# A change to a kernel

A Trainium2 kernel in Tile. Each change is traced through the code before it is run; then its result is given, and at the end why.

## The inputs

From the reference program:

~~~python
kernel_name = 'mk_xattn_seq_d1_seqx_r4_95ed9b'
~~~

The reference program's inputs, by name, type and shape:

~~~text
x: float32 [4, 512, 512]
ctx_2048: float32 [4, 512, 512]
mask_BxS2_bf1: bool [4, 512]
L0_xattn_ln1_w: float32 [512]
L0_xattn_ln1_b: float32 [512]
L0_xattn_q_w: float32 [512, 512]
L0_xattn_q_b: float32 [512]
L0_xattn_k_w: float32 [512, 512]
L0_xattn_k_b: float32 [512]
L0_xattn_v_w: float32 [512, 512]
L0_xattn_v_b: float32 [512]
L0_xattn_cproj_w: float32 [512, 512]
L0_xattn_cproj_b: float32 [512]
L0_xattn_ln2_w: float32 [512]
L0_xattn_ln2_b: float32 [512]
L0_xattn_fc_w: float32 [512, 2048]
L0_xattn_fc_b: float32 [2048]
L0_xattn_proj_w: float32 [2048, 512]
L0_xattn_proj_b: float32 [512]
~~~

## The kernel

This version passes the check below.

~~~python
from contextlib import ExitStack
import numpy as np
import concourse.bass as bass
import concourse.tile as tile
from concourse import mybir
from concourse.bass import ts
from concourse.masks import make_identity
from concourse._compat import with_exitstack
F32 = mybir.dt.float32
U8 = mybir.dt.uint8
AF = mybir.ActivationFunctionType
ALU = mybir.AluOpType
PSUM = bass.MemoryType.PSUM
FMAX = float(np.finfo(np.float32).max)
EPS = 1e-5
P = 128
B, L, D, H = 4, 512, 512, 16
HD = D // H
INNER = 4 * D
NT = L // P
ND = D // P
NG = ND
HG = H // NG
NF = INNER // P
NQ = 4
FQ = NF // NQ
NI = P // HD
NW = B * NG
AHEAD = 3
SPLIT = 1
FIRST = 2
LAG = 4
IN_G = (1, 3, 5, 7)
IN_XE = (25, 27, 29, 31)
AT = {u: (u - 5) // 2 for u in (5, 7, 9, 11, 13, 15, 17, 19, 53, 55, 57, 59, 61, 63)}
BY_ACT = ((1, 1), (1, 2))
NORM_ACT = BY_ACT + ((2, 0),)
MW = 8
WARM = 9
PW = 2 * NT * HG * HD
LN1W, LN1B, QB, KB, LN2W, LN2B, FCB = 0, 4, 8, 12, 16, 20, 24
NVEC = 24 + NF
@with_exitstack
def xattn_block(ctx: ExitStack, tc: tile.TileContext, x, encT, mask, q_w, k_w, v_w, c_w, fc_w, p_w, vecs, rows, out):
    nc = tc.nc
    scale = float(np.float32(1.0) / np.sqrt(HD).astype(np.float32))
    def pools(stack, **bufs):
        return [stack.enter_context(tc.tile_pool(name=n, bufs=k)) for n, k in bufs.items()]
    const, keep, hids, tiles, small = pools(ctx, const=1, keep=1, hids=6, tiles=4, small=4)
    dram = ctx.enter_context(tc.tile_pool(name="dram", bufs=1, space=bass.MemoryType.DRAM))
    ps_acc = ctx.enter_context(tc.tile_pool(name="ps_acc", bufs=4, space=PSUM))
    att = ctx.enter_context(ExitStack())
    one, two, five = pools(att, one=1, two=2, five=5)
    ps_sc = att.enter_context(tc.tile_pool(name="ps_sc", bufs=1, space=PSUM))
    ctx.enter_context(tc.manual_schedule())
    ident = const.tile([P, P], F32, tag="ident", name="ident")
    vec = const.tile([P, NVEC], F32, tag="vec", name="vec")
    row = const.tile([P, 3, D], F32, tag="row", name="row")
    m8 = one.tile([P, L], U8, tag="m8", name="m8")
    nhalf = const.tile([P, NT], F32, tag="nhalf", name="nhalf")
    qb = const.tile([P, NG], F32, tag="qb", name="qb")
    wc = one.tile([P, ND, D], F32, tag="wc", name="wc")
    xe = one.tile([P, NI * (PW + 2 * HD)], F32, tag="xe", name="xe")
    gt = const.tile([P, NI * (PW + 2 * HD)], F32, tag="gt", name="gt")
    eT, xT = (xe[:, i * ND * L : (i + 1) * ND * L].rearrange("p (d l) -> p d l", d=ND) for i in range(2))
    gT = [gt[:, i * FQ * L : (i + 1) * FQ * L].rearrange("p (k l) -> p k l", k=FQ) for i in range(2)]
    pbt = const.tile([P, NF * D], F32, tag="pbt", name="pbt")
    ptt = const.tile([P, 3 * (NF // 2) * (D // 2)], F32, tag="ptt", name="ptt")
    pb = pbt.rearrange("p (c i n) -> p c i n", c=NF // 2, i=2)
    pt = ptt.rearrange("p (s c n) -> p s c n", s=3, c=NF // 2)
    ys = const.tile([P, 3, 2, L // 2], F32, tag="ys", name="ys")
    wsum = const.tile([P, 2, 3, 2, P], F32, tag="wsum", name="wsum")
    def k_q(w, i):
        n = w % 4 * 2 + i
        return pbt[:, n * D : (n + 1) * D]
    def mlp_w(n):
        n = n % MW + MW
        return pbt[:, n * D : (n + 1) * D]
    def score_tile():
        n = count[2] % 6
        count[2] += 1
        n = n // 2 * 4 + n % 2
        return ptt[:, n * D : (n + 1) * D]
    def score_pair():
        n = (count[2] - 1) % 6 // 2 * 4
        return ptt[:, n * D : (n + 2) * D]
    def kqv_w(w, i):
        n = 4 * i + 2 + w % 2
        return ptt[:, n * D : (n + 1) * D].rearrange("p (d f) -> p d f", d=ND)
    S = {}
    count = [0, 0, 0, 0, 0]
    Q = [nc.sync]
    def acc_tile(name):
        return ps_acc.tile([P, D], F32, tag="acc", name=name)
    def ln_stat(key, t, src):
        if t == 0:
            S["mv", key] = small.tile([P, NT, 2], F32, tag="mv", name=f"mv{key[0]}_{key[1]}")
        st = small.tile([P, 6], F32, tag="st", name=f"st{key[0]}_{key[1]}_{t}")
        nc.vector.bn_stats(st, src)
        nc.vector.bn_aggr(S["mv", key][:, t, :], st)
    def ln_rs(key):
        ve = small.tile([P, NT], F32, tag="ve", name=f"ve{key[0]}_{key[1]}")
        nc.gpsimd.tensor_scalar(ve, S["mv", key][:, :, 1], EPS, 1.0, ALU.add, ALU.mult)
        rs = small.tile([P, NT], F32, tag="rs", name=f"rs{key[0]}_{key[1]}")
        nc.gpsimd.tensor_tensor(rs, ve, nhalf, ALU.pow)
        S["rs", key] = rs
        if key in NORM_ACT:
            nm = small.tile([P, NT], F32, tag="nm", name=f"nm{key[0]}_{key[1]}")
            nc.gpsimd.tensor_tensor(nm, S["mv", key][:, :, 0], rs, ALU.mult)
            nc.gpsimd.tensor_scalar(nm, nm, -1.0, 0.0, ALU.mult, ALU.add)
            S["nm", key] = nm
    def ln_norm(key, t, dst, src):
        if key in NORM_ACT:
            nc.scalar.activation(
                dst, src, AF.Identity, bias=S["nm", key][:, t : t + 1], scale=S["rs", key][:, t : t + 1]
            )
            return
        nc.vector.tensor_scalar(
            dst, src, S["mv", key][:, t, 0:1], S["rs", key][:, t : t + 1], ALU.subtract, ALU.mult
        )
    def ln_turn(key, d, xn, dst):
        w, bi = (LN1W, LN1B) if key[0] == 1 else (LN2W, LN2B)
        tp = acc_tile(f"tp{key[0]}_{key[1]}_{d}")
        for t in range(NT):
            nc.tensor.transpose(tp[:, ts(t, P)], xn[t][:, ts(d, P)], ident)
        wd, bd = vec[:, w + d : w + d + 1], vec[:, bi + d : bi + d + 1]
        if d in (1, 2) and key not in BY_ACT:
            nc.vector.tensor_scalar(dst[:, d, :], tp, wd, bd, ALU.mult, ALU.add)
        else:
            nc.scalar.activation(dst[:, d, :], tp, AF.Identity, bias=bd, scale=wd)
    def queue(b):
        return Q[0] if b else nc.sync
    def load_enc(b):
        for d in range(ND):
            queue(b).dma_start(out=eT[:, d, :], in_=encT[b, ts(d, P), :])
    def load_x(b):
        S["xn", b] = [tiles.tile([P, D], F32, tag="xn", name=f"xn1_{b}_{t}") for t in range(NT)]
        for t in range(NT):
            queue(b).dma_start(out=S["xn", b][t], in_=x[b, ts(t, P), :])
    def ln1(b, part):
        xn = S["xn", b]
        for t in range(NT):
            if part == 2:
                ln_norm((1, b), t, xn[t], xn[t])
            elif t // 2 == part:
                ln_stat((1, b), t, xn[t])
        if part == 1:
            ln_rs((1, b))
    def ln1_turn(b, d):
        ln_turn((1, b), d, S["xn", b], xT)
    def load_mask(b, queue):
        queue.dma_start(out=m8, in_=mask[b : b + 1, :].broadcast_to([P, L]))
    def make_mb(b):
        mb = one.tile([P, L], F32, tag="mb", name=f"mb_{b}")
        nc.vector.tensor_scalar(mb, m8, 0.0, FMAX, ALU.is_equal, ALU.mult)
        if b + 1 < B:
            load_mask(b + 1, nc.gpsimd)
        S["mb", b] = mb
    def load_w(w, queue=None, names=("wk", "wq", "wv")):
        if w >= NW:
            return
        g = w % NG
        for i, (n, src) in enumerate((("wk", k_w), ("wq", q_w), ("wv", v_w))):
            if n in names:
                S[n, w] = kqv_w(w, i)
                (queue or Q[0]).dma_start(out=S[n, w], in_=src[:, g, :, :])
    def prep_k(w):
        b, g = divmod(w, NG)
        kT = k_q(w, 0)
        acc = acc_tile(f"acck_{w}")
        for d in range(ND):
            nc.tensor.matmul(acc, S["wk", w][:, d, :], eT[:, d, :], start=(d == 0), stop=(d == ND - 1))
        load_w(w + 2, names=("wk",))
        nc.scalar.activation(kT, acc, AF.Identity, bias=vec[:, KB + g : KB + g + 1], scale=1.0)
        S["kT", w] = kT
    def prep_q(w):
        b, g = divmod(w, NG)
        qT = k_q(w, 1)
        acc = acc_tile(f"accq_{w}")
        for d in range(ND):
            nc.tensor.matmul(acc, S["wq", w][:, d, :], xT[:, d, :], start=(d == 0), stop=(d == ND - 1))
        load_w(w + 2, names=("wq",))
        nc.scalar.activation(qT, acc, AF.Identity, bias=qb[:, g : g + 1], scale=-scale)
        S["qT", w] = qT
    def prep_v(w):
        b = w // NG
        v = five.tile([P, NT, P], F32, tag="v", name=f"v_{w}")
        acc = acc_tile(f"accv_{w}")
        for t in range(NT):
            for d in range(ND):
                nc.tensor.matmul(
                    acc[:, ts(t, P)], eT[:, d, ts(t, P)], S["wv", w][:, d, :],
                    start=(d == 0), stop=(d == ND - 1),
                )
        load_w(w + 2, names=("wv",))
        nc.scalar.copy(v, acc.rearrange("p (t f) -> p t f", t=NT))
        S["v", w] = v
        if w:
            v_bias(w)
    def v_bias(w):
        v, bias = S["v", w], row[:, 2, ts(w % NG, P)]
        nc.gpsimd.tensor_tensor(v, v, bias[:, None, :].broadcast_to([P, NT, P]), ALU.add)
    def scores(w, qt):
        if qt == 0:
            S["sums", w] = small.tile([P, NT, HG], F32, tag="sums", name=f"sums_{w}")
        qT, kT, sums = S["qT", w], S["kT", w], S["sums", w]
        sc = ps_sc.tile([P, HG, L], F32, tag="sc", name=f"sc_{w}_{qt}")
        for h in range(HG):
            r = slice(h * HD, (h + 1) * HD)
            nc.tensor.matmul(sc[:, h, :], qT[r, ts(qt, P)], kT[r, :], start=True, stop=True)
        for h in range(HG):
            s = score_tile()
            mn = small.tile([P, 1], F32, tag="mn", name=f"mn_{w}_{qt}_{h}")
            nc.vector.tensor_tensor_reduce(
                out=s, in0=sc[:, h, :], in1=S["mb", w // NG], scale=1.0, scalar=FMAX,
                op0=ALU.add, op1=ALU.min, accum_out=mn,
            )
            nc.scalar.activation(s, s, AF.Exp, bias=mn, scale=-1.0, accum_out=sums[:, qt, h : h + 1])
            if h % 2:
                S["ps", w, qt, h // 2] = score_pair()
    def turn(w, qt):
        half, q = divmod(qt, 2)
        if q == 0:
            S["tb", w, half] = two.tile([P, NI, PW + 2 * HD], F32, tag="tb", name=f"tb_{w}_{half}")
        tb = S["tb", w, half]
        tv = tb[:, :, :PW].rearrange("p j (a t h q) -> p a h t j q", a=2, t=NT, h=HG)
        two_heads = [(tv[:, q, 2 * k : 2 * k + 2], S["ps", w, qt, k]) for k in range(HG // 2)]
        for k in range(HG // 2 - q):
            nc.vector.transpose(*two_heads[k])
        if q == 0:
            return
        rs = small.tile([P, 2, HG], F32, tag="rsum", name=f"rsum_{w}_{half}")
        nc.vector.reciprocal(rs, S["sums", w][:, 2 * half : 2 * half + 2, :])
        rr = one.tile([P, 2, HG, HD], F32, tag="rr", name=f"rr_{w}_{half}")
        nc.scalar.copy(rr, rs[:, :, :, None].broadcast_to([P, 2, HG, HD]))
        nc.vector.transpose(*two_heads[-1])
        nc.vector.transpose(
            tb[:, :, PW:].rearrange("p j (a q) -> p a j q", a=2), rr.rearrange("p a h d -> p (a h d)")
        )
        waiting.append((w, half))
        if w < NW - 1 or half == 0:
            exchange()
    waiting, held = [], []
    def exchange():
        while waiting:
            w, half = waiting[0]
            if 2 * w + half not in IN_G + IN_XE:
                if held:
                    return
                held.append((w, half))
            waiting.pop(0)
            copies(w, half)
    def copies(w, half):
        tb = S["tb", w, half]
        pair = 2 * w + half
        if pair in IN_G or pair in IN_XE:
            pT = (gt if pair in IN_G else xe).rearrange("p (i n) -> p i n", i=NI)
        else:
            pT = one.tile([P, NI, PW + 2 * HD], F32, tag="pT", name=f"pT_{w}_{half}")
        for d in range(NI):
            for i in (0, 2, 1, 3):
                j = (i + d) % NI
                q = nc.scalar if w == NW - 1 and half and i % 2 else nc.sync
                q.dma_start(out=pT[ts(j, HD), i], in_=tb[ts(i, HD), j])
        S["pT", w, half] = pT
    def attend(w, half):
        b, g = divmod(w, NG)
        if g == 0 and half == 0:
            S["oT", b] = one.tile([P, NG, L], F32, tag="oT", name=f"oT_{b}")
        v, pT = S["v", w], S["pT", w, half]
        av = acc_tile(f"av_{w}_{half}")
        o = S["oT", b][:, g, ts(half, 2 * P)]
        shape, kw = "p (a i q) -> p a i q", dict(a=2, i=NI)
        pv = pT[:, :, :PW].rearrange("p i (a t h q) -> p t h a i q", a=2, t=NT, h=HG)
        p = [[pv[:, t, h] for h in range(HG)] for t in range(NT)]
        r = pT[:, :, PW:].rearrange("p i (a q) -> p a i q", a=2)
        for t in range(NT):
            for h in range(HG):
                nc.tensor.matmul(
                    av[ts(h, HD), : 2 * P].rearrange(shape, **kw), v[:, t, ts(h, HD)], p[t][h],
                    start=(t == 0), stop=(t == NT - 1),
                )
        o, a = o.rearrange(shape, **kw), av[:, : 2 * P].rearrange(shape, **kw)
        nc.vector.tensor_tensor(o, a, r, ALU.mult)
        if (w, half) in held:
            held.remove((w, half))
        exchange()
    def add_row(h, i):
        nc.gpsimd.tensor_tensor(h, h, row[:, i, :], ALU.add)
    def stays(b, t):
        return b == 0 or b == SPLIT and t < 2
    def load_h(b, *ts_):
        if ("xa", b) not in S:
            S["xa", b] = dram.tile([L, D], F32, tag=f"xa{b}", name=f"xa{b}")
        for t in ts_:
            if b == B - 1:
                S["h", b, t] = k_q(t // 2, t % 2)
            else:
                pool, tag = (hids, "hid") if stays(b, t) else (tiles, "xn")
                S["h", b, t] = pool.tile([P, D], F32, tag=tag, name=f"h_{b}_{t}")
            Q[0].dma_start(out=S["h", b, t], in_=x[b, ts(t, P), :])
            if stays(b, t):
                S["hid", b, t] = S["h", b, t]
    def c_bias(b):
        for t in range(NT):
            add_row(S["h", b, t], 0)
    def cproj(b, t):
        h = S["h", b, t]
        acc = acc_tile(f"accc_{b}_{t}")
        for g in range(NG):
            nc.tensor.matmul(acc, S["oT", b][:, g, ts(t, P)], wc[:, g, :], start=(g == 0), stop=(g == NG - 1))
        nc.vector.tensor_tensor(h, acc, h, ALU.add)
        if not stays(b, t):
            (nc.sync if b == B - 1 else nc.gpsimd).dma_start(out=S["xa", b][ts(t, P), :], in_=h)
    def load_xn(b):
        for t in range(NT):
            S["h", b, t] = tiles.tile([P, D], F32, tag="xn", name=f"hn_{b}_{t}")
            Q[0].dma_start(out=S["h", b, t], in_=S["xa", b][ts(t, P), :])
    def load_hid(b, ts_):
        for t in ts_:
            if ("hid", b, t) not in S:
                S["hid", b, t] = hids.tile([P, D], F32, tag="hid", name=f"hid_{b}_{t}")
            Q[0].dma_start(out=S["hid", b, t], in_=S["xa", b][ts(t, P), :])
        for t in ts_:
            add_row(S["hid", b, t], 1)
    def stat2(b, t):
        ln_stat((2, b), t, S["h", b, t])
    def norm2(b, t):
        h = S["h", b, t]
        y = tiles.tile([P, D], F32, tag="xn", name=f"xn2_{b}_{t}") if stays(b, t) else h
        S.setdefault(("yn", b), {})[t] = y
        ln_norm((2, b), t, y, h)
    def proj_bias(b):
        for t in range(NT):
            if stays(b, t):
                add_row(S["hid", b, t], 1)
    def ln2_turn(b, d):
        if d == 0:
            S["yT", b] = keep.tile([P, ND, L], F32, tag="yT", name=f"yT_{b}")
        ln_turn((2, b), d, S["yn", b], S["yT", b])
    weights, products = [], []
    for b in range(SPLIT + 1):
        steps = [("fc", 0), ("fc", 1), ("p", 0), ("fc", 2), ("p", 1), ("fc", 3), ("p", 2), ("p", 3)]
        for name, q in steps if b < SPLIT else [(n, q) for n, q in steps if q < FIRST]:
            for k in range(FQ):
                last = len(products) + (k if name == "fc" else NT - 1)
                weights.append((name, b, q * FQ + k, last))
            products += [(name, b, q, k) for k in range(FQ)]
    weights += [("p", SPLIT, FIRST * FQ + k, None) for k in range(MW)]
    def load_mlp():
        while count[0] < len(weights) and (count[0] < MW or weights[count[0] - MW][3] < count[1]):
            name, b, f, _ = weights[count[0]]
            w = mlp_w(count[0])
            if name == "fc":
                w = w.rearrange("p (d f) -> p d f", d=ND)
            Q[0].dma_start(out=w, in_=fc_w[:, f, :, :] if name == "fc" else p_w[ts(f, P), :])
            S[name + "w", b, f] = w
            count[0] += 1
    NP = NF // 2
    HL = L // 2
    def sub(o, x0, x1, engine=None):
        (engine or nc.vector).tensor_tensor(o, x0, x1, ALU.subtract)
    def add(engine, o, x0, x1):
        engine.tensor_tensor(o, x0, x1, ALU.add)
    def a_sums(a11, a12, a21, a22, s1, s2, s3, s4, engine=None):
        add(engine or nc.vector, s1, a21, a22)
        sub(s3, a11, a21, engine)
        sub(s2, s1, a11, engine)
        sub(s4, a12, s2, engine)
    def b_sums(b11, b12, b21, b22, t1, t2, t3, t4):
        sub(t1, b12, b11)
        sub(t2, b22, t1)
        sub(t3, b22, b12)
        sub(t4, b21, t2)
    def y_blocks(b):
        return [S["yT", b][:, 2 * k : 2 * k + 2, j * HL : (j + 1) * HL] for k in range(2) for j in range(2)]
    def y_sums(b):
        y11, y12, y21, y22 = y_blocks(b)
        e = nc.vector if b else nc.gpsimd
        sub(ys[:, 0], y12, y11)
        sub(ys[:, 1], y22, ys[:, 0])
        sub(y12, y22, y12, e)
        sub(ys[:, 2], y21, ys[:, 1], e)
    def acc_half(name):
        return acc_tile(name).rearrange("p (i l) -> p i l", i=2)
    def fc_seven(b, c, g, a, s, half):
        y11, t3, y21, y22 = y_blocks(b)
        t1, t2, t4 = (ys[:, i] for i in range(3))
        s1, s2, s3, s4 = s
        q1, q26 = (acc_half(f"{n}_{b}_{c}") for n in ("q1", "q26"))
        q57, q34 = (half(f"{n}_{b}_{c}") for n in ("q57", "q34"))
        p1 = small.tile([P, HL], F32, tag="p1", bufs=1, name=f"p1_{b}_{c}")
        g = g.rearrange("p i (j l) -> p (i j) l", j=2)
        def product(o, x, y):
            for k in range(2):
                nc.tensor.matmul(o, x[:, k], y[:, k], start=(k == 0), stop=(k == 1))
        product(q1[:, 0], a[0][:, 0:2], y11)
        nc.scalar.copy(p1, q1[:, 0])
        product(q26[:, 0], a[0][:, 2:4], y21)
        product(q26[:, 1], s2, t2)
        add(nc.vector, g[:, 0:4:3], q26, p1[:, None, :].broadcast_to([P, 2, HL]))
        product(q57[:, 1], s3, t3)
        product(q57[:, 0], s1, t1)
        u2 = g[:, 3:4]
        add(nc.vector, g[:, 1:3], q57, u2.broadcast_to([P, 2, HL]))
        add(nc.vector, g[:, 3], q57[:, 0], g[:, 2])
        product(q34[:, 0], s4, y22)
        product(q34[:, 1], a[1][:, 2:4], t4)
        add(nc.vector, g[:, 1:3], q34, g[:, 1:3])
        for i in range(2):
            f = 2 * c + i
            h = g[:, 2 * i : 2 * i + 2]
            nc.scalar.activation(h, h, AF.Gelu_apprx_tanh, bias=vec[:, FCB + f : FCB + f + 1], scale=1.0)
    fc_pairs = [(b, c) for b in range(SPLIT) for c in range(NP)]
    def raw_pair(b, c):
        return [S["fcw", b, 2 * c + i] for i in range(2)]
    def fc_sums():
        while count[3] < len(fc_pairs) and count[3] < count[4] + 2:
            b, c = fc_pairs[count[3]]
            if ("fcw", b, 2 * c + 1) not in S:
                return
            x, y = raw_pair(b, c)
            s = wsum[:, count[3] % 2]
            a_sums(x[:, :2], x[:, 2:], y[:, :2], y[:, 2:], s[:, 0], s[:, 1], y[:, :2], s[:, 2], nc.gpsimd)
            S["ws", b, c] = s[:, 0], s[:, 1], y[:, :2], s[:, 2]
            count[3] += 1
    def fc(b, f):
        q, k = divmod(f, FQ)
        acc = acc_tile(f"accf_{b}_{f}")
        for d in range(ND):
            nc.tensor.matmul(acc, S["fcw", b, f][:, d, :], S["yT", b][:, d, :], start=(d == 0), stop=(d == ND - 1))
        nc.scalar.activation(
            gT[q % 2][:, k, :], acc, AF.Gelu_apprx_tanh, bias=vec[:, FCB + f : FCB + f + 1], scale=1.0
        )
        count[1] += 1
        load_mlp()
    def fc_by_pair(b, c):
        q, k = divmod(2 * c, FQ)
        fc_seven(b, c, gT[q % 2][:, k : k + 2, :], raw_pair(b, c), S["ws", b, c], acc_half)
        count[1] += 2
        count[4] += 1
        load_mlp()
        fc_sums()
    def proj(b, q, t):
        acc = acc_tile(f"accp_{b}_{q}_{t}")
        for k in range(FQ):
            nc.tensor.matmul(
                acc, gT[q % 2][:, k, ts(t, P)], S["pw", b, q * FQ + k], start=(k == 0), stop=(k == FQ - 1)
            )
        h = S["hid", b, t]
        nc.vector.tensor_tensor(h, acc, h, ALU.add)
        if q == NQ - 1:
            (nc.gpsimd if b == 0 else nc.sync).dma_start(out=out[b, ts(t, P), :], in_=h)
        count[1] += 1
        load_mlp()
        fc_sums()
    wa = [gt[:, i * 2048 : i * 2048 + 1024].rearrange("p (i d f) -> p i d f", i=2, d=ND) for i in range(2)]
    ws = [gt[:, i * 2048 + 1024 : i * 2048 + 2048].rearrange("p (i k f) -> p i k f", i=4, k=2) for i in range(2)]
    def load_wa(c):
        for i in range(2):
            nc.sync.dma_start(out=wa[c % 2][:, i], in_=fc_w[:, 2 * c + i, :, :])
    def sum_wa(c):
        a = wa[c % 2]
        a_sums(a[:, 0, :2], a[:, 0, 2:], a[:, 1, :2], a[:, 1, 2:], *(ws[c % 2][:, i] for i in range(4)))
    def p_sums(c):
        c = slice(c, c + 2)
        b11, b12, b21, b22 = (pb[:, c, k, j * HL : (j + 1) * HL] for k in range(2) for j in range(2))
        b_sums(b11, b12, b21, b22, pt[:, 0, c], pt[:, 1, c], b12, pt[:, 2, c])
    def last_mlps():
        last, = pools(ctx, last=1)
        ps_last = ctx.enter_context(tc.tile_pool(name="ps_last", bufs=4, space=PSUM))
        ga = last.tile([P, NP, 2, L], F32, tag="ga", name="ga")
        gs = last.tile([P, 3, NP, HL], F32, tag="gs", name="gs")
        hl = last.tile([P, NT, D], F32, tag="hl", name="hl")
        for t in range(NT):
            S["hid", SPLIT + 1, t] = hl[:, t]
        p1p, u2p, u3p = (last.tile([P, 2, HL], F32, tag=n, name=n) for n in ("p1p", "u2p", "u3p"))
        p1s = last.tile([P, 2, P], F32, tag="p1s", name="p1s")
        tt = last.tile([P, 4, 3, NP // 2, P], F32, tag="tt", name="tt")
        w_more = wsum.rearrange("p a s k f -> p (a s k) f")
        x_more = [
            gt[:, n : n + NP // 2 * P].rearrange("p (c n) -> p c n", c=NP // 2) for n in (1024, 1536, 3072)
        ]
        def more(i):
            return [w_more[:, 4 * n : 4 * n + 4] if i == 4 else tt[:, i, n] for n in range(3)]
        def quarters(m):
            return [m[:, i * NP // 2 : (i + 1) * NP // 2, ts(j, P)] for i in range(2) for j in range(2)]
        def w_sums(i, w):
            w11, w12, w21, w22 = quarters(w)
            t1, t2, t4 = more(i)
            return [lambda o=o, x=x, y=y: sub(o, x, y) for o, x, y in (
                (t1, w12, w11), (t2, w22, t1), (w12, w22, w12), (t4, w21, t2)
            )]
        def x_sums(x, free):
            x11, x21, x12, x22 = quarters(x)
            s1, s2, s4 = free if isinstance(free, list) else quarters(free)[:3]
            add(nc.vector, s1, x21, x22)
            sub(s2, s1, x11)
            sub(x21, x11, x21)
            sub(s4, x12, s2, nc.gpsimd)
        def forty_nine(b, name, o, x, w, free, i):
            x11, s3, x12, x22 = quarters(x)
            s1, s2, s4 = free if isinstance(free, list) else quarters(free)[:3]
            w11, t3, w21, w22 = quarters(w)
            t1, t2, t4 = more(i)
            r1, r26 = (acc_tile(f"{n}{name}_{b}").rearrange("p (i n) -> p i n", i=4) for n in ("r1", "r26"))
            r57, r34 = (
                ps_last.tile([P, 4, P], F32, tag="half", name=f"{n}{name}_{b}") for n in ("r57", "r34")
            )
            o = o.rearrange("p t (j n) -> p (t j) n", j=2)
            p1 = p1s[:, i % 2]
            def product(r, x, w):
                for c in range(NP // 2):
                    nc.tensor.matmul(r, x[:, c], w[:, c], start=(c == 0), stop=(c == NP // 2 - 1))
            product(r1[:, 0], x11, w11)
            nc.scalar.copy(p1, r1[:, 0])
            product(r26[:, 0], x12, w21)
            product(r26[:, 1], s2, t2)
            add(nc.vector, o[:, 0:4:3], r26[:, :2], p1[:, None, :].broadcast_to([P, 2, P]))
            product(r57[:, 1], s3, t3)
            product(r57[:, 0], s1, t1)
            add(nc.vector, o[:, 1:3], r57[:, :2], o[:, 3:4].broadcast_to([P, 2, P]))
            add(nc.vector, o[:, 3], r57[:, 0], o[:, 2])
            product(r34[:, 0], s4, w22)
            product(r34[:, 1], x22, t4)
            add(nc.vector, o[:, 1:3], r34[:, :2], o[:, 1:3])
        def half_tile(name):
            return ps_last.tile([P, 2, HL], F32, tag="half", name=name)
        def g_sums(c):
            c = slice(c, c + 2)
            a11, a12, a21, a22 = (ga[:, c, k, j * HL : (j + 1) * HL] for j in range(2) for k in range(2))
            a_sums(a11, a12, a21, a22, gs[:, 0, c], gs[:, 1, c], a21, gs[:, 2, c])
        def fc_pair(b, c, sums):
            sums()
            fc_seven(b, c, ga[:, c], [wa[c % 2][:, i] for i in range(2)],
                     [ws[c % 2][:, i] for i in range(4)], half_tile)
        def project(b, pairs, sums, turns, middle):
            g11, g12, g21, g22 = (ga[:, :, k, j * HL : (j + 1) * HL] for j in range(2) for k in range(2))
            b11, b12, b21, b22 = (pb[:, :, k, j * HL : (j + 1) * HL] for k in range(2) for j in range(2))
            t1, t2, t3, t4 = pt[:, 0], pt[:, 1], b12, pt[:, 2]
            s1, s2, s3, s4 = gs[:, 0], gs[:, 1], g21, gs[:, 2]
            def product(o, a, w, ts_=range(2)):
                for t in ts_:
                    for c in pairs:
                        nc.tensor.matmul(
                            o[:, t], a[:, c, ts(t, P)], w[:, c], start=(c == pairs[0]), stop=(c == pairs[-1])
                        )
            def hid(i, j, t):
                return S["hid", b, 2 * i + t][:, j * HL : (j + 1) * HL]
            def join(engine, i, j, src):
                for t in range(2):
                    add(engine, hid(i, j, t), src[:, t], hid(i, j, t))
            def store(i, j):
                for t in range(2):
                    nc.sync.dma_start(out=out[b, ts(2 * i + t, P), j * HL : (j + 1) * HL], in_=hid(i, j, t))
            q1 = acc_half(f"q1p_{b}")
            steps = [(t, c) for c_ in (pairs[:-1], pairs[-1:]) for t in range(2) for c in c_]
            for n, (t, c) in enumerate(steps):
                nc.tensor.matmul(
                    q1[:, t], g11[:, c, ts(t, P)], b11[:, c],
                    start=n == 0, stop=c == pairs[-1], skip_group_check=t > 0,
                )
            nc.scalar.copy(p1p, q1)
            sums()
            if b > SPLIT:
                if b == B - 1:
                    x_sums(g12, x_more)
                else:
                    split(4)
                x_sums(s4, g11)
                if b == B - 1:
                    forty_nine(b, "2", u3p, g12, b21, x_more, 4)
                    q2 = u3p
                else:
                    q2 = acc_half(f"q2p_{b}")
                    product(q2, g12, b21)
                turns()
                join(nc.gpsimd, 0, 0, p1p)
                join(nc.gpsimd if b == B - 1 else nc.vector, 0, 0, q2)
                store(0, 0)
                x_sums(s2, g12)
                if b < B - 1:
                    split(4)
                forty_nine(b, "3", u3p, s4, b22, g11, 0)
                join(nc.gpsimd, 0, 1, u3p)
                x_sums(s3, s4)
                forty_nine(b, "6", u2p, s2, t2, g12, 1)
                add(nc.vector, u2p, u2p, p1p)
                x_sums(s1, s2)
                forty_nine(b, "7", u3p, s3, t3, s4, 2)
                add(nc.vector, u3p, u3p, u2p)
                for i, j, src in ((0, 1, u2p), (1, 0, u3p), (1, 1, u3p)):
                    join(nc.gpsimd, i, j, src)
                forty_nine(b, "5", p1p, s1, t1, s2, 3)
                join(nc.vector, 0, 1, p1p)
                join(nc.vector, 1, 1, p1p)
            else:
                q2 = acc_half(f"q2p_{b}")
                product(q2, g12, b21)
                turns()
                q3 = half_tile(f"q3p_{b}")
                product(q3, s4, b22)
                join(nc.vector, 0, 0, q2)
                join(nc.gpsimd, 0, 0, p1p)
                store(0, 0)
                q6 = acc_half(f"q6p_{b}")
                product(q6, s2, t2)
                add(nc.vector, u2p, q6, p1p)
                join(nc.vector, 0, 1, q3)
                q7 = half_tile(f"q7p_{b}")
                product(q7, s3, t3)
                add(nc.vector, u3p, q7, u2p)
                for i, j, src in ((0, 1, u2p), (1, 0, u3p), (1, 1, u3p)):
                    join(nc.gpsimd, i, j, src)
                q5 = half_tile(f"q5p_{b}")
                product(q5, s1, t1)
                join(nc.vector, 0, 1, q5)
                join(nc.vector, 1, 1, q5)
            store(0, 1)
            store(1, 1)
            middle()
            q4 = half_tile(f"q4p_{b}"), acc_half(f"q4p_{b}")
            for t in range(2):
                product(q4[t], g22, t4, (t,))
                add(nc.vector, hid(1, 0, t), q4[t][:, t], hid(1, 0, t))
                nc.sync.dma_start(out=out[b, ts(2 + t, P), :HL], in_=hid(1, 0, t))
        y_sums(SPLIT)
        half = FIRST * FQ // 2
        to_split = (
            w_sums(2, pb[:, :, 0, HL:]) + w_sums(3, pt[:, 0])
            + w_sums(0, pb[:, :, 1, HL:]) + w_sums(1, pt[:, 1]) + w_sums(4, pb[:, :, 1, :HL])
        )
        splits = {(B - 2, 1): 2, (B - 2, 3): 3, (B - 2, 5): 3, (B - 1, 1): 2, (B - 1, 3): 2}
        def split(n):
            for _ in range(n):
                to_split.pop(0)()
        for b, pairs, new in (
            (SPLIT, range(half, NP), range(half)), (SPLIT + 1, range(NP), ()), (SPLIT + 2, range(NP), ())
        ):
            for c in pairs:
                def sums(b=b, c=c):
                    if c + 1 < NP:
                        sum_wa(c + 1)
                    split(splits.get((b, c), 0))
                fc_pair(b, c, sums)
                if c + 2 < NP:
                    load_wa(c + 2)
                elif b + 1 < B:
                    load_wa(c + 2 - NP)
                if new:
                    n = (c - half + 2) % half
                    for i in range(2):
                        nc.sync.dma_start(out=pb[:, n, i, :], in_=p_w[ts(2 * n + i, P), :])
                if c % 2 == 0 and c != pairs[0]:
                    g_sums(c - 2)
                if b == B - 3 and c < NP - 1:
                    stat2(B - 1, c - pairs[0])
                if b == B - 2:
                    if c == 0:
                        stat2(b + 1, NT - 1)
                        ln_rs((2, b + 1))
                    for t in {4: (0,), 5: (1, 2), 7: (3,)}.get(c, ()):
                        norm2(b + 1, t)
            g_sums(NP - 2)
            def sums(b=b, new=new):
                for c in new[::2]:
                    p_sums(c)
                if b + 1 < B:
                    load_hid(b + 1, range(NT))
            def turns(b=b):
                if b + 1 < B:
                    run(turns2(b + 1))
                if b == SPLIT:
                    load_xn(B - 1)
            def middle(b=b):
                if b + 1 < B:
                    y_sums(b + 1)
                    sum_wa(0)
            project(b, pairs, sums, turns, middle)
    CHAIN, TURN = 3.4, 0.5
    def do(fn):
        return [(0.0, fn)]
    def A(w):
        if w >= NW:
            return []
        return [
            (CHAIN, lambda: prep_k(w)),
            (CHAIN, lambda: prep_q(w)),
            (CHAIN, lambda: prep_v(w)),
        ]
    def C(b):
        return [(CHAIN, lambda t=t: cproj(b, t)) for t in range(NT)]
    def turns1(b):
        return [(TURN, lambda d=d: ln1_turn(b, d)) for d in range(ND)]
    def turns2(b):
        return [(TURN, lambda d=d: ln2_turn(b, d)) for d in range(ND)]
    def FC(b, q):
        if b < SPLIT:
            return [(2 * CHAIN * 7 / 8, lambda c=c: fc_by_pair(b, c)) for c in range(q * FQ // 2, (q + 1) * FQ // 2)]
        return [(CHAIN, lambda f=f: fc(b, f)) for f in range(q * FQ, (q + 1) * FQ)]
    def PJ(b, q):
        return [(CHAIN, lambda t=t: proj(b, q, t)) for t in range(NT)]
    def inputs(b):
        ln = [(0.0, lambda part=part: ln1(b, part)) for part in range(3)]
        return do(lambda: load_x(b)), ln, turns1(b), do(lambda: load_enc(b))
    def run(work, budget=None):
        spent = 0.0
        while work and (budget is None or spent + work[0][0] / 2 <= budget):
            cost, fn = work.pop(0)
            fn()
            spent += cost
        return spent
    load_w(0, nc.sync, ("wk",))
    nc.scalar.dma_start(out=vec, in_=vecs)
    make_identity(nc, ident)
    nc.gpsimd.memset(nhalf, -0.5)
    load_enc(0)
    load_w(0, nc.sync, ("wv",))
    load_x(0)
    load_w(1, nc.sync, ("wk",))
    load_w(0, nc.sync, ("wq",))
    warm = acc_tile("warm")
    for _ in range(WARM):
        nc.tensor.matmul(warm[:, :P], ident, ident, start=True, stop=True)
    nc.sync.dma_start(out=row, in_=rows[None, :, :].broadcast_to([P, 3, D]))
    load_mask(0, nc.sync)
    load_w(1, nc.sync, ("wv", "wq"))
    load_mlp()
    for part in range(3):
        ln1(0, part)
    prep_k(0)
    prep_v(0)
    prep_k(1)
    run(turns1(0))
    x1, x2, x3, x4 = inputs(1)
    run(x1)
    load_h(0, *range(NT))
    nc.sync.dma_start(out=wc, in_=c_w)
    make_mb(0)
    nc.vector.tensor_scalar(qb, vec[:, QB : QB + NG], 0.0, -scale, ALU.add, ALU.mult)
    prep_q(0)
    v_bias(0)
    first = [[] for _ in range(NW)]
    later = [[] for _ in range(NW)]
    k2, q2, v2 = A(2)
    k3, q3, v3 = A(3)
    k4, q4, v4 = A(4)
    k5, q5, v5 = A(5)
    k6, q6, v6 = A(6)
    first[0] = (
        [(CHAIN, lambda: prep_v(1))], [v2, k2] + x2[:1], [k3, (CHAIN, lambda: (prep_v(3), load_enc(1)))] + x2[1:2],
        [(CHAIN, lambda: prep_q(1))]
    )
    first[1] = [q2] + x2[2:], [k4], [v4], [q3]
    first[2] = x3[:2] + [k5], x3[2:], [v5], [q4]
    first[3] = [q5], [k6], [v6], [q6] + do(lambda: c_bias(0))
    mlp = []
    for p in range(SPLIT):
        mlp += FC(p, 0) + FC(p, 1) + PJ(p, 0) + FC(p, 2) + PJ(p, 1) + FC(p, 3) + PJ(p, 2) + PJ(p, 3)
    mlp += FC(SPLIT, 0) + FC(SPLIT, 1) + PJ(SPLIT, 0) + PJ(SPLIT, 1)
    def some(n):
        taken = []
        while n > 0:
            n -= 1 if mlp[0][0] == CHAIN else 2
            taken.append(mlp.pop(0))
        assert n == 0
        return taken
    def hid_(b, *ts_):
        return do(lambda: load_hid(b, ts_))
    def h_(b, *ts_):
        return do(lambda: load_h(b, *ts_))
    def cb(b):
        return do(lambda: c_bias(b))
    def pb_(b):
        return do(lambda: proj_bias(b))
    def rs(b):
        return do(lambda: ln_rs((2, b)))
    def stat(b, *ts_):
        return do(lambda: [stat2(b, t) for t in ts_])
    def norm(b, *ts_):
        return do(lambda: [norm2(b, t) for t in ts_])
    x1, x2, x3, x4 = inputs(2)
    k, q, v = A(7)
    c, t2 = C(0), turns2(0)
    first[4] = x1 + [k, q, v] + x4
    later[4] = c[:1] + x2[:1] + c[1:2] + x2[1:2] + c[2:3] + x2[2:] + c[3:]
    k, q, v = A(8)
    first[5] = (
        [k] + stat(0, 0, 1, 2, 3) + rs(0) + do(fc_sums) + x3 + norm(0, 0, 1, 2, 3) + [v], [q] + t2 + do(lambda: y_sums(0)), some(2) + pb_(0), some(2)
    )
    k, q, v = A(9)
    x1, x2, x3, x4 = inputs(3)
    first[6] = [k, q] + some(4) + [v] + x1
    k, q, v = A(10)
    first[7] = [k, q] + x2[:1] + some(2) + x2[1:2] + some(2) + [v]
    k, q, v = A(11)
    first[8] = h_(1, 0, 1) + x2[2:] + [k, q] + x3[:2] + some(2) + x3[2:3] + [v] + x3[3:] + h_(1, 2, 3) + x4
    later[8] = cb(1) + C(1)
    k, q, v = A(12)
    first[9] = [q] + some(2) + [k] + some(2) + [v]
    k, q, v = A(13)
    first[10] = [k, q] + some(4) + [v]
    k, q, v = A(14)
    t2 = turns2(1)
    first[11] = (
        [k, q] + stat(1, 0, 1, 2, 3) + rs(1), some(2) + norm(1, 0, 1, 2, 3), some(1) + t2[:2] + [v],
        t2[2:] + pb_(1) + some(1) + h_(2, 2, 3, 0, 1)
    )
    k, q, v = A(15)
    c = C(2)
    first[12] = [k, q], cb(2) + [v], c[:2], c[2:]
    first[13] = some(1), some(1) + stat(2, 0, 1), some(1) + stat(2, 2, 3) + rs(2), some(2)
    first[14] = some(1) + norm(2, 0, 1), some(1) + norm(2, 2, 3), some(2), some(1)
    first[15] = hid_(1, 2, 3) + some(1), some(1), some(1), some(2)
    for w in range(NW):
        if w and w % NG == 0:
            make_mb(w // NG)
        work, rest = first[w], later[w]
        by_unit = isinstance(work, tuple)
        share = 0 if by_unit else sum(c for c, _ in work + rest) / NT
        due = 0.0
        for qt in range(NT):
            u = w * NT + qt
            pair = AT.get(u, (u - LAG) // 2 if u >= LAG and u % 2 == 0 else None)
            if pair in AT.values() and u not in AT:
                pair = None
            if pair is not None:
                attend(*divmod(pair, 2))
            scores(w, qt)
            turn(w, qt)
            if by_unit:
                run(work[qt])
                continue
            if qt == 2:
                work, rest = work + rest, []
            due += share / 2
            due -= run(work, due)
            due += share / 2
            due -= run(work, due)
        if not by_unit:
            run(work + rest)
    exchange()
    first_c = FIRST * FQ // 2
    load_h(B - 1, *range(NT))
    c_bias(B - 1)
    run(some(2))
    attend(NW - 1, 0)
    run(some(2))
    load_wa(first_c)
    run(some(2))
    p_sums(first_c)
    attend(NW - 1, 1)
    run(mlp)
    load_wa(first_c + 1)
    sum_wa(first_c)
    c = C(B - 1)
    run(c[:2])
    p_sums(first_c + 2)
    run(c[2:])
    att.close()
    last_mlps()
def kernel(**inputs):
    import concourse.bacc as bacc
    from concourse.bass_utils import run_bass_kernel_spmd
    a = {k.replace("L0_xattn_", ""): np.ascontiguousarray(v) for k, v in inputs.items()}
    def chunks(v):
        return v.reshape(-1, P).T
    def by_partition(w):
        return np.ascontiguousarray(w.reshape(-1, P, w.shape[1]).transpose(1, 0, 2))
    def by_chunk(w):
        return np.ascontiguousarray(w.reshape(-1, P, w.shape[1] // P, P).transpose(1, 2, 0, 3))
    arrays = {
        "x": a["x"],
        "encT": np.ascontiguousarray(a["ctx_2048"].transpose(0, 2, 1)),
        "mask": a["mask_BxS2_bf1"].view(np.uint8),
        "q_w": by_chunk(a["q_w"]),
        "k_w": by_chunk(a["k_w"]),
        "v_w": by_chunk(a["v_w"]),
        "c_w": by_partition(a["cproj_w"]),
        "fc_w": by_chunk(a["fc_w"]),
        "p_w": a["proj_w"],
        "vecs": np.ascontiguousarray(
            np.concatenate([chunks(a[n]) for n in ("ln1_w", "ln1_b", "q_b", "k_b", "ln2_w", "ln2_b", "fc_b")], axis=1)
        ),
        "rows": np.stack([a["cproj_b"], a["proj_b"], a["v_b"]]),
    }
    arrays = {f"{n}_dram": v for n, v in arrays.items()}
    nc = bacc.Bacc("TRN2", target_bir_lowering=False, num_devices=1, dynamic_dma_scratch_size=4096)
    args = [
        nc.dram_tensor(n, v.shape, mybir.dt.from_np(v.dtype), kind="ExternalInput").ap() for n, v in arrays.items()
    ]
    args.append(nc.dram_tensor("out_dram", (B, L, D), F32, kind="ExternalOutput").ap())
    with tile.TileContext(nc) as tc:
        xattn_block(tc, *args)
    r = run_bass_kernel_spmd(nc, [arrays], core_ids=[0])
    return r.results[0]["out_dram"]
~~~

## The check

Each version is built for the chip and then run in the instruction-level simulator with its race detector on. The run must end, and the outputs must be finite and agree with the reference within bounds. A version can fail by a data race, a semaphore race, a deadlock, NaN or inf, wrong values, a read of memory that it has not written, or a refusal by the build. The simulator fills memory that was never written with NaN and refuses most reads of bytes that still belong to an earlier tile. Tile gives a tile its slot at its first write; tiles of one tag take their slots in the order in which the code first writes them, while other ready work may be reordered; a deadlock over slots is found when the kernel is built.

## Change 1, to the kernel above

~~~diff
--- before.py
+++ after.py
@@ -783,10 +783,12 @@
     k, q, v = A(7)
     c, t2 = C(0), turns2(0)
     first[4] = x1 + [k, q, v] + x4
-    later[4] = c[:1] + x2[:1] + c[1:2] + x2[1:2] + c[2:3] + x2[2:] + c[3:]
+    later[4] = (
+        c[:1] + x2[:1] + c[1:2] + x2[1:2] + stat(0, 0) + c[2:3] + x2[2:] + stat(0, 1) + c[3:] + x3 + stat(0, 2, 3) + rs(0)
+    )
     k, q, v = A(8)
     first[5] = (
-        [k] + stat(0, 0, 1, 2, 3) + rs(0) + do(fc_sums) + x3 + norm(0, 0, 1, 2, 3) + [v], [q] + t2 + do(lambda: y_sums(0)), some(2) + pb_(0), some(2)
+        norm(0, 0, 1, 2, 3) + [k] + do(fc_sums) + [v], t2 + [q] + do(lambda: y_sums(0)), some(2) + pb_(0), some(2)
     )
     k, q, v = A(9)
     x1, x2, x3, x4 = inputs(3)
~~~

### Trace

1. The diff, in order.
 - `later[4]`: adds `stat(0, 0)`, `stat(0, 1)`, `x3` (`turns1(2)`, four items of cost `TURN` = 0.5), `stat(0, 2, 3)` and `rs(0)`. Touches `xT`, `acc` PSUM, and tags `mv`, `st`, `ve`, `rs`, `nm`.
 - `first[5]`: drops the stats, `rs(0)` and `x3`; `norm` goes ahead of `[k]`, and `t2` ahead of `[q]`. Touches tag `xn`, `yT`, `xT`.

2. Does moving `x3` overwrite `xT` too early? Batch 1's last reader is `prep_q(7)`, in `first[4]`, which is drained before `later[4]`. Batch 2's first reader is `prep_q(8)`, in `first[5]` unit 1. `x3` falls between them, after all of `x2` has normalised `S["xn", 2]`. This closes.

3. Do the tags hold? `norm2(0, t)` takes four `xn` slots (bufs=4), needing batch 2's four `xn1_2` tiles released; their last readers are the transposes in `x3`, now traced earlier. `mv` has 4 slots, enough for (1,2) and (2,0). `nm` for (2,0) exists because the key is in `NORM_ACT`; `rs(0)` comes before `norm`. `first[5]` is still a tuple of four lists, so `work[qt]` is valid. These close.

4. Does each `stat2(0, t)` follow `cproj(0, t)`? `c[0]` precedes `stat(0, 0)`, `c[1]` precedes `stat(0, 1)`, and `c[3]` precedes `stat(0, 2, 3)`. List order is correct.

5. `later[4]` is a list and `first[4]` is a list, so w=4 is paced by `share = sum(c for c, _ in work + rest) / NT`. The added items cost 4 × 0.5 = 2.0. Before: 7 × 3.4 = 23.8, share 5.95, half 2.975. After: 25.8, share 6.45, half 3.225. Pacing matters if a `cproj` depends on an `attend` issued inside w=4.

6. The dependency: `cproj(0, t)` reads `S["oT", b][:, g, ts(t, P)]` for g = 0..3. `attend` writes `S["oT", b][:, g, ts(half, 2 * P)]`. For t=2 the read is columns 256:384, half 1; at g=3 that is written only by `attend(3, 1)`, pair 7. `AT` gives pair (u-5)//2: u=17 yields 6, u=19 yields 7. At u=16 and u=18 the fallback gives 6 and 7, which are in `AT.values()` with u not in `AT`, hence None. So `attend(3, 1)` is traced at w=4, qt=3, and `cproj(0, 2)` must not run at qt=2.

7. Old pacing (condition `spent + cost / 2 <= budget`).
 - qt=0: due 2.975 runs x1, k, leaving -0.425; due 2.55 runs q, leaving -0.85.
 - qt=1: due 2.125 runs v, leaving -1.275; due 1.7 runs x4.
 - qt=2: due 4.675 runs c0 and part 0; c1 needs 5.1, stop, leaving 1.275. Due 4.25 runs c1 and part 1 (3.4 <= 4.25); c2 needs 5.1, stop.
 So c2 waits for qt=3, after `attend(3, 1)`.

8. New pacing.
 - qt=0: due 3.225 runs x1, k, leaving -0.175; due 3.05 runs q, leaving -0.35.
 - qt=1: due 2.875 runs v; x4 needs 3.4, stop, leaving -0.525. Due 2.7 runs x4 at no cost, leaving 2.7.
 - qt=2: `work` takes in `rest`. Due 5.925: c0, spent 3.4; part 0; c1 needs 5.1 <= 5.925, so it runs, spent 6.8; part 1 needs 6.8, stop, leaving -0.875. Due 2.35: part 1 and `stat(0, 0)` at cost 0, then c2 needs 1.7 <= 2.35 and runs.
 `cproj(0, 2)` is therefore traced at u=18, one unit before `attend(3, 1)`.

9. What does that matmul read? `oT_0` is the first tile of tag `oT` in pool `one` (bufs=1). Its chunk g=3, columns 256:384, has no earlier writer. Dependency tracking follows traced order: it can only hold the later `attend` write behind this read and cannot supply the data. c0 and c1 use half 0, complete at u=17, so they are sound. c3 comes later.

10. Weighing: the certain fault is in `cproj(0, 2)`, whose g=3 stationary slice is unwritten on every schedule. The cause met first is the read of never-written SBUF. Failure is forecast by that read.

Verdict before the run: it reads memory that it has not written, or goes out of bounds (chance of passing: 3 in 100).

### Result

The version read memory that it had not written, or went out of bounds.

~~~text
RuntimeError: Attempt to read data for sbuf tensor oT_0_517 (id: 81) accessed memory that's uninitialized
~~~

## Trying a fix

Steps 6, 8 and 9 found it: `oT_0_517` is tile `oT_0`, read by `cproj(0, 2)` at u=18 before `attend(3, 1)` writes it. The repair must pin `c[2:3]` to qt=3; listing w=4 by unit does so independently of costs.

~~~diff
--- before.py
+++ after.py
@@ -783,7 +783,7 @@
     k, q, v = A(7)
     c, t2 = C(0), turns2(0)
-    first[4] = x1 + [k, q, v] + x4
-    later[4] = (
-        c[:1] + x2[:1] + c[1:2] + x2[1:2] + stat(0, 0) + c[2:3] + x2[2:] + stat(0, 1) + c[3:] + x3 + stat(0, 2, 3) + rs(0)
+    first[4] = (
+        x1 + [k, q], [v] + x4, c[:1] + x2[:1] + c[1:2] + x2[1:2] + stat(0, 0),
+        c[2:3] + x2[2:] + stat(0, 1) + c[3:] + x3 + stat(0, 2, 3) + rs(0)
     )
     k, q, v = A(8)
~~~

A tuple makes `by_unit` true, so `c[2:3]` runs at u=19, after `attend(3, 1)`, while the first two projections stay at u=18, after `attend(3, 0)`. All four finish before `oT_1` takes the single slot at u=20. The order of the work is otherwise that of the change. The remaining risk is a hidden fault in the earlier turns, statistics or `xn` slots, but their writers and last readers are traced in order. Chance of passing: 91 in 100.

The patched version passed the check.

The run confirms that with `c[2:3]` at qt=3 no unwritten byte of `oT_0` is read, and that the earlier turns and statistics pass; the patched version was not run on a chip. The patch cures the fault and keeps every moved item. It gives up cost pacing in w=4. Keeping the list and moving `c[2:3]` and all that follows it in the list to qt=3 would be another place, untested.

## Why change 1 failed

The rule comes from the code and the message: a slice must be written, in traced order, before a product reads it, since tracking can only hold a later write behind the read. Before the change the budget 4.25 at u=18, short of the 5.1 that c2 needed, protected the read; no line stated the order. A chip would be harmed too (not run): the matmul would take whatever bytes lay in that slice, so the output rows would be wrong.

The trace in hindsight. The forecast of failure was right, by the true cause. Steps 6 to 9 decided it and hold: the budgets, before and after the change, hold on a recount, as do the four stops (c1 and c2 in step 7, x4 and part 1 in step 8).

Step 10 forecast the uninitialised read; the message confirms the read. The moved `x3`, the `norm` order and the tags, closed in steps 2 and 3, keep the same order in the patched version, whose pass agrees with those closings.

To carry over. When work is added to a list paced by summed cost, recompute the budget for each unit and check that no item now runs before the `attend` that writes what it reads. Here 2.0 of extra cost moved a `cproj` one unit earlier.
